# A change to a kernel

A Trainium2 kernel in raw Bass. Each change is traced through the code before it is run; then its result is given, and at the end why.

## The inputs

From the reference program:

~~~python
kernel_name = 'mk_flamingo_gated_d1_seqx_r2_793fd1'
~~~

The reference program's inputs, by name, type and shape:

~~~text
x: float32 [4, 1024, 1024]
ctx_1024: float32 [4, 1024, 512]
g_xattn: float32 [1]
g_ffn: float32 [1]
L0_xattn_in_proj_w: float32 [1024, 512]
L0_xattn_conv_w: float32 [1024, 4]
L0_xattn_conv_b: float32 [1024]
L0_xattn_x_proj_w: float32 [64, 1024]
L0_xattn_dt_proj_w: float32 [1024, 32]
L0_xattn_dt_proj_b: float32 [1024]
L0_xattn_A_log: float32 [1024, 16]
L0_xattn_D: float32 [1024]
L0_ffn_gate_w: float32 [32, 1024]
L0_ffn_gate_bias: float32 [32]
L0_ffn_w1: float32 [32, 1024, 512]
L0_ffn_w2: float32 [32, 512, 1024]
L0_ffn_w3: float32 [32, 1024, 512]
L0_ffn_shared_gate: float32 [1024, 1024]
L0_ffn_shared_up: float32 [1024, 1024]
L0_ffn_shared_down: float32 [1024, 1024]
~~~

## The kernel

This version passes the check below. Parts that the changes do not touch are left out, as marked.

~~~python
from contextlib import ExitStack
import concourse.bass as bass
from concourse import mybir
P = 128
B, L, DM = 4, 1024, 512
DI, NST, DR, DC = 1024, 16, 32, 4
H, F, FS = 1024, 512, 1024
NE, TOPK, NG, TG = 32, 4, 4, 2
CAP = 2 * (2 * 512 * TOPK // NE)
NT = B * L
SCALE, EPS = 2.0, 1e-5
ET = DI // P
KD = DM // P
KH = H // P
TT = NT // P
ST = NE * CAP // P
TPE = CAP // P
HB = 512
NEWTON = 4
ROOT = 3 + 3 * NEWTON
ROUTE = 27
# ... lines 22 to 26 left out
I32 = mybir.dt.int32
U32 = mybir.dt.uint32
AX = mybir.AxisListType.X
def after(eng, sem, value):
    if isinstance(value, int):
        if value > 0:
            eng.wait_ge(sem, value)
    else:
        assert value.min_val > 0
        eng.wait_ge(sem, value)
def turns(eng, n, body, last=False, first=1):
    for i in range(first):
        body(i)
    with eng.Fori(first, n - last) as i:
# ... lines 41 to 46 stand in the diff
    def start(self, turn):
        self.turn, self.n = turn, 0
    def end(self):
        assert self.n == self.per, (self.n, self.per)
    def then(self, ins, gate=None):
        ins.then_inc(self.sem, 1)
        self.n += 1
        self.eng.wait_ge(self.sem, self.turn * self.per + self.n)
        if gate is not None:
            self.eng.sem_inc(gate, 1)
def inverse_root(st, dve, y, var, tmp):
    st.then(dve.tensor_scalar(tmp[:, 0:1], var, EPS, None, ALU.add))
    st.then(dve.tensor_scalar(tmp[:, 1:2].bitcast(I32), tmp[:, 0:1].bitcast(I32), 1, None, ALU.arith_shift_right))
    st.then(dve.tensor_scalar(y.bitcast(I32), tmp[:, 1:2].bitcast(I32), -1.0, float(0x5F3759DF), ALU.mult, ALU.add))
    for _ in range(NEWTON):
        st.then(dve.scalar_tensor_tensor(out=tmp[:, 1:2], in0=y, scalar=y, in1=tmp[:, 0:1], op0=ALU.mult, op1=ALU.mult))
        st.then(dve.tensor_scalar(tmp[:, 1:2], tmp[:, 1:2], -0.5, 1.5, ALU.mult, ALU.add))
        st.then(dve.tensor_tensor(y, y, tmp[:, 1:2], ALU.mult))
# ... lines 65 to 71 stand in the diff
        conv_w = sb("conv_w", [P, ET, DC])
        conv_b = sb("conv_b", [P, ET])
        dt_b = sb("dt_b", [P, ET])
        a_neg = sb("a_neg", [P, ET, NST + 1])
        ctxT = sb("ctxT", [P, KD, L])
        xpad = sb("xpad", [P, 2, L + DC])
# ... lines 78 to 85 left out
        stats = sb("stats", [P, 12])
        mv = sb("mv", [P, 2])
        rstd = sb("rstd", [P, 2, 2])
        root = sb("root", [P, 2])
        psX = [ctx.enter_context(nc.psum_tensor(f"psX{i}", [P, L], F32)) for i in range(2)]
        psD = ctx.enter_context(nc.psum_tensor("psD", [DR + 2 * NST, L], F32))
        s_w = sem("p1_weights")
# ... lines 93 to 98 left out
        s_u = sem("p1_u_ready")
# ... lines 100 to 103 left out
        s_ln = sem("p1_ln_done")
# ... lines 105 to 114 left out
        s_ch = sem("p1_dve_steps")
# ... lines 116 to 119 left out
        block = ctx.enter_context(nc.Block())
# ... lines 121 to 248 left out
        def _(dve):
# ... lines 250 to 253 left out
            def batch(b):
                st.start(b)
                for et in range(ET):
# ... lines 257 to 278 left out
                    dve.scalar_tensor_tensor(out=c, in0=xpad[:, et % 2, DC - 1:DC - 1 + L],
                                             scalar=conv_w[:, et, DC - 1:DC], in1=c, op0=ALU.mult,
                                             op1=ALU.add).then_inc(s_conv, 1)
                for et in range(ET):
# ... lines 283 to 289 left out
                    dve.tensor_tensor(c, ebuf[:, et, :], c, ALU.subtract).then_inc(s_cor, 1)
                    if et >= 2:
                        after(dve, s_dl, b * ET + et - 1)
                        dve.tensor_tensor(ebuf[:, et - 2, :], rbuf[:, et - 2, :], u[:, et - 2, :],
                                          ALU.mult).then_inc(s_du, 1)
                for et in (ET - 2, ET - 1):
                    after(dve, s_dl, b * ET + et + 1)
                    dve.tensor_tensor(ebuf[:, et, :], rbuf[:, et, :], u[:, et, :], ALU.mult).then_inc(s_du, 1)
# ... lines 298 to 300 left out
        def _(pool):
            def batch(b):
                for et in range(ET):
                    after(pool, s_ln, b * ET + et + 1)
                    after(pool, s_cor, b * ET + et + 1)
                    pool.tensor_tensor(lbuf[:, et % 2, :], lbuf[:, et % 2, :], cbuf[:, et % 2, :], ALU.add).then_inc(s_lc, 1)
                    after(pool, s_lc, b * ET + et + 1)
                    pool.tensor_tensor(rbuf[:, et, :], rbuf[:, et, :], lbuf[:, et % 2, :], ALU.add).then_inc(s_dl, 1)
            turns(pool, B, batch)
# ... lines 310 to 316 stand in the diff
        gate = sb("gate2", [P, 1])
        bc = sb("bc", [P, NST, 2, L])
        ad = sb("ad", [P, 2, NST + 1])
        dl = sb("dl", [P, 2, L])
        du = sb("du", [P, 2, L])
# ... lines 322 to 329 left out
        psy = ctx.enter_context(nc.psum_tensor("psy", [P, L], F32))
        pst = ctx.enter_context(nc.psum_tensor("pst", [P, ET, P], F32))
        s_c = sem("p2_constants")
        s_gate = sem("p2_gate")
        s_bc = [sem(f"p2_bc_loaded{n}") for n in range(NST)]
# ... lines 335 to 347 left out
        block = ctx.enter_context(nc.Block())
        @block.sync
        def _(sp):
            def load(i, par):
                sp.dma_start(dl[:, par, :], dr["dl"][i]).then_inc(s_ld[par], 16)
                sp.dma_start(du[:, par, :], dr["du"][i]).then_inc(s_ld[par], 16)
                sp.dma_start(ad[:, par, :], dr["a"][i % ET]).then_inc(s_ld[par], 16)
                sp.dma_start(ut[:, par, :], dr["u"][i]).then_inc(s_ul[par], 16)
                sp.dma_start(sz[:, par, :], dr["sz"][i]).then_inc(s_ul[par], 16)
            def store(i, b, et):
                sp.dma_start(dr["x1"][b].rearrange("(t p) (e c) -> e p t c", p=P, c=P)[et],
                             xl[:, et % 2, :].rearrange("p (t c) -> p t c", c=P)).then_inc(s_xst[et % 2], 16)
# ... lines 360 to 387 left out
        def _(act):
            act.wait_ge(s_c, 32)
            act.activation(gate[:], gate[:], ACT.Tanh).then_inc(s_gate, 1)
            def pair(j):
                for par in range(2):
                    i = j * 2 + par
                    act.wait_ge(s_ld[par], j * 48 + 48)
                    for n in range(NST):
                        after(act, s_scan, i * NST + n - 1)
                        act.activation(da[n % 2][:, :], dl[:, par, :], ACT.Exp, scale=ad[:, par, n:n + 1]).then_inc(s_da, 1)
            turns(act, NU // 2, pair)
        @block.gpsimd
        def _(pool):
            def pair(j):
                for par in range(2):
                    i = j * 2 + par
                    pool.wait_ge(s_ld[par], j * 48 + 48)
                    for n in range(NST):
                        pool.wait_ge(s_bc[n], (j // (ET // 2)) * 16 + 16)
                        after(pool, s_scan, i * NST + n - 1)
                        pool.tensor_tensor(dbu[:, n % 2, :], du[:, par, :], bc[:, n, 0, :], ALU.mult).then_inc(s_dbu, 1)
            turns(pool, NU // 2, pair)
# ... lines 410 to 424 left out
            def residual(i, j, par):
                dve.wait_ge(s_xl[par], j * 16 + 16)
                dve.wait_ge(s_tr, i + 1)
                dve.tensor_tensor(xl[:, par, :], xl[:, par, :], pst[:, :, :].rearrange("p t c -> p (t c)"),
                                  ALU.add).then_inc(s_add, 1)
# ... lines 430 to 453 left out
        def _(pe):
            pe.wait_ge(s_c, 32)
            def spread(i):
                pe.wait_ge(s_t2, i + 1)
                after(pe, s_add, i)
                for t in range(L // P):
                    mm = pe.transpose(pst[:, t, :], yt[:, t * P:(t + 1) * P], ident[:])
                mm.then_inc(s_tr, 1)
            def pair(j):
                for par in range(2):
                    i = j * 2 + par
                    first = isinstance(j, int) and i == 0
                    for n in range(NST):
                        if n == 0:
                            after(pe, s_t1, i)
                        pe.wait_ge(s_hc, i * NST + n + 1)
                        for hb in range(2):
                            mm = pe.matmul(psy[:, hb * HB:(hb + 1) * HB], ident[:], hc[:, n % 2, hb * HB:(hb + 1) * HB],
                                           start=(n == 0), stop=(n == NST - 1))
                        mm.then_inc(s_ys, 1)
                        if n == 1 and not first:
# ... lines 475 to 730 stand in the diff
                scf = sc[:].rearrange("p g e -> p (g e)")
                st.then(dve.tensor_scalar(scores[:], th[:], 0.5, 0.5, ALU.mult, ALU.add))
                st.then(dve.tensor_tensor(scf, scores[:], bias[:], ALU.add), s_fence)
                for g in range(NG):
                    ins = dve.max(gm[:, g, :], sc[:, g, :])
# ... lines 736 to 752 left out
                dve.tensor_reduce(mask[:], oh[:].rearrange("p k e -> p e k"), AX, ALU.add).then_inc(s_mask, 1)
# ... lines 754 to 759 left out
            def queue(t, j, par):
                dve.wait_ge(s_pos, t + 1)
                dve.tensor_tensor(ow[:], oh[:], psR[:, NE:2 * NE].unsqueeze(1).to_broadcast([P, TOPK, NE]),
                                  ALU.mult).then_inc(s_posr, 1)
                dve.wait_ge(s_mask, t + 1)
                dve.wait_ge(s_posr, t + 1)
# ... lines 766 to 772 left out
                dve.tensor_copy(si[:, par, :], sf[:]).then_inc(s_slot, 1)
                dve.scalar_tensor_tensor(out=weights[:, bass.ds(t * TOPK, TOPK)], in0=pos[:], scalar=float(CAP), in1=w4[:],
                                         op0=ALU.is_lt, op1=ALU.mult)
                st.then(dve.tensor_copy(slots[:, bass.ds(t * TOPK, TOPK)], sf[:]))
                st.end()
            def pair(j):
# ... lines 779 to 806 stand in the diff
        raw = sb("raw", [P, 2, WN])
        wsp = sb("wsp", [P, WR, 2, WN], F32R)
        ident = sb("ident4", [P, P])
        ids = sb("ids", [P, IR], I32)
        xg = sb("xg", [P, TPE, H])
        xT = sb("xgT", [P, TPE, 2, KH, P], F32R)
        sg = sb("sg4", [P, TPE, F])
        hT = sb("hT4", [P, TPE, 2, KF, P], F32R)
        ob = sb("ob", [P, TPE, H])
        psG = [ps(f"psG4{t}", [P, F]) for t in range(TPE)]
        psU = [ps(f"psU4{t}", [P, F]) for t in range(TPE)]
        psO = [ps(f"psO4{t}", [P, HB]) for t in range(2)]
        psT = [ps(f"psT4{t}", [P, 4, P]) for t in range(2)]
        s_c = sem("p4_constants")
        s_raw = [sem(f"p4_matrix_loaded{i}") for i in range(2)]
# ... lines 822 to 824 left out
        s_whi = sem("p4_matrix_heads")
        s_wlo = sem("p4_matrix_rests")
# ... lines 827 to 829 left out
        s_g = sem("p4_gate_product")
        s_u = sem("p4_up_product")
        s_sg = sem("p4_silu")
        s_h = sem("p4_hidden")
        s_d = sem("p4_down_product")
        s_oa = sem("p4_out_first_half")
        s_ob = sem("p4_out_second_half")
        s_carry = sem("p4_pool_carry")
        block = ctx.enter_context(nc.Block())
# ... lines 839 to 921 left out
            def product(dst, lhs, rhs, done):
                for n, (l, r) in enumerate(zip(lhs, rhs)):
                    pe.matmul(dst, l[0], r[0], start=(n == 0), stop=False)
                    pe.matmul(dst, l[0], r[1], start=False, stop=False)
                    mm = pe.matmul(dst, l[1], r[0], start=False, stop=(n == len(lhs) - 1))
                mm.then_inc(done, 1)
# ... lines 928 to 1003 left out
        def _(dve):
# ... lines 1005 to 1007 left out
            def matrix_rest(e, j, x, m):
                c, slot = (3 * x + m) % 2, (3 * x + m) % WR
                dve.wait_ge(s_whi, 3 * e + m + 1)
                dve.tensor_tensor(wsp[:, slot, 1, :], raw[:, c, :], f32(wsp[:, slot, 0, :]), ALU.subtract).then_inc(s_wlo, 1)
            def out_half(e, t):
                dve.wait_ge(s_d, 4 * e + 2 * t + 2)
                after(dve, s_obst[t], e * 16)
                dve.tensor_copy(ob[:, t, HB:H], psO[1][:]).then_inc(s_ob, 1)
            def expert(e, j, x):
                last = isinstance(e, int) and e == NE - 1
# ... lines 1018 to 1021 left out
                for t in range(TPE):
                    dve.wait_ge(s_sg, TPE * e + t + 1)
                    dve.wait_ge(s_u, TPE * e + t + 1)
                    dve.tensor_tensor(sg[:, t, :], sg[:, t, :], psU[t][:], ALU.mult).then_inc(s_h, 1)
# ... lines 1026 to 1029 left out
                out_half(e, 1)
            for n in range(HEAD):
                rest("x", n // 2, n, n % 2, xT[:, n // 2, :, 4 * (n % 2):4 * (n % 2) + 4, :], None)
            matrix_rest(0, 0, 0, 0)
            matrix_rest(0, 0, 0, 1)
            turns(dve, NE // XT, four(expert), last=True)
# ... lines 1036 to 1042 stand in the diff
        si = sb("si5", [P, CR, TOPK], I32)
        s_zero = sem("p5_rows_zero")
        s_si = sem("p5_slots")
        s_y = [sem(f"p5_rows_gathered{i}") for i in range(CR)]
        s_ac = [sem(f"p5_acc_loaded{i}") for i in range(CR)]
        s_out = [sem(f"p5_out_stored{i}") for i in range(CR)]
        s_sum = sem("p5_sum_steps")
        s_carry = sem("p5_pool_carry")
        block = ctx.enter_context(nc.Block())
# ... lines 1052 to 1055 left out
                    body(j * CR + r, j, r)
            return turn
        @block.sync
        def _(sp):
            def tile(t, j, r):
                if not (isinstance(t, int) and t < 2):
# ... lines 1062 to 1068 stand in the diff
                sp.dma_start(o[t], ac[:, t % CR, :]).then_inc(s_out[t % CR], 16)
            for s in s_out:
                sp.wait_ge(s, 16 * TT // CR)
        @block.gpsimd
        def _(pool):
            pool.wait_ge(s_zero, CR)
            def tile(t, j, r):
                after(pool, s_sum, (j - 1) * CR * TOPK + (r + 1) * TOPK if not (isinstance(j, int) and j == 0) else 0)
                pool.tensor_copy(si[:, r, :], slots[:, bass.ds(t * TOPK, TOPK)]).then_inc(s_si, 1)
                pool.wait_ge(s_si, t + 1)
                pool.sem_inc(s_carry, 1)
                for k in range(TOPK):
                    pool.indirect_dma_start(y[:, r, k, :], None, dr["ob"],
                                            bass.IndirectOffsetOnAxis(ap=si[:, r, k:k + 1], axis=0),
                                            bounds_check=NE * CAP - 1, oob_is_err=False).then_inc(s_y[r], 16)
            turns(pool, TT // CR, group(tile))
        @block.vector
        def _(dve):
            for r in range(CR):
                dve.memset(y[:, r], 0.0).then_inc(s_zero, 1)
            def tile(t, j, r):
                dve.wait_ge(s_ac[r], j * 16 + 16)
                dve.wait_ge(s_y[r], j * 16 * TOPK + 16 * TOPK)
                for k in range(TOPK):
                    if k:
                        dve.wait_ge(s_sum, t * TOPK + k)
                    dve.scalar_tensor_tensor(out=ac[:, r, :], in0=y[:, r, k, :], scalar=weights[:, bass.ds(t * TOPK + k, 1)],
                                             in1=ac[:, r, :], op0=ALU.mult, op1=ALU.add).then_inc(s_sum, 1)
            turns(dve, TT // CR, group(tile))
def program(nc, io, out):
# ... lines 1099 to 1110 stand in the diff
           L0_xattn_dt_proj_w, L0_xattn_dt_proj_b, L0_xattn_A_log, L0_xattn_D, L0_ffn_gate_w, L0_ffn_gate_bias,
           L0_ffn_w1, L0_ffn_w2, L0_ffn_w3, L0_ffn_shared_gate, L0_ffn_shared_up, L0_ffn_shared_down):
    import numpy as np
    import concourse.bacc as bacc
    from concourse.bass_utils import run_bass_kernel_spmd
    per_tile = lambda v: np.ascontiguousarray(np.asarray(v).reshape(-1, P).T)
    t = lambda v: np.ascontiguousarray(np.asarray(v).T)
    arrays = dict(
# ... lines 1119 to 1122 left out
        ident=np.eye(P, dtype=np.float32), tri=np.triu(np.ones((P, P), np.float32), 1),
        iota=np.arange(NE, dtype=np.float32), lower=np.tril(np.ones((NG, NG), np.float32), -1).reshape(-1),
        tok=(np.arange(P)[:, None] + P * np.arange(2)[None, :]).astype(np.int32), gate_w=t(L0_ffn_gate_w),
        gate_b=np.asarray(L0_ffn_gate_bias), w1=np.asarray(L0_ffn_w1), w2=np.asarray(L0_ffn_w2), w3=np.asarray(L0_ffn_w3),
        w_sg=np.asarray(L0_ffn_shared_gate), w_su=np.asarray(L0_ffn_shared_up), w_sd=np.asarray(L0_ffn_shared_down))
    nc = bacc.Bacc("TRN2", target_bir_lowering=False, num_devices=1)
    io = {k: nc.dram_tensor("in_" + k, a.shape, mybir.dt.from_np(a.dtype), kind="ExternalInput").ap()
# ... lines 1130 to 1134 left out
~~~

## The check

Each version is built for the chip and then run in the instruction-level simulator with its race detector on. The run must end, and the outputs must be finite and agree with the reference within bounds. A version can fail by a data race, a semaphore race, a deadlock, NaN or inf, wrong values, a read of memory that it has not written, or a refusal by the build. The simulator fills memory that was never written with NaN and refuses most reads of bytes that still belong to an earlier tile.

## Change 1, to the kernel above

~~~diff
--- before.py
+++ after.py
@@ -41,6 +41,13 @@
         body(i)
     if last:
         body(n - 1)
+class Semaphores(list):
+    def __init__(self, nc, ctx):
+        self.nc = nc
+        ctx.callback(nc.clear_and_free_semaphores, self)
+    def __call__(self, name):
+        self.append(self.nc.alloc_semaphore(name))
+        return self[-1]
 class Steps:
     def __init__(self, eng, sem, per):
         self.eng, self.sem, self.per, self.n, self.turn = eng, sem, per, 0, 0
@@ -65,7 +72,7 @@
 def mamba_inputs(nc, io, dr):
     with ExitStack() as ctx:
         sb = lambda name, shape, dt=F32: ctx.enter_context(nc.sbuf_tensor(name, shape, dt))
-        sem = lambda name: ctx.enter_context(nc.semaphore(name))
+        sem = Semaphores(nc, ctx)
         w_in = sb("w_in", [P, KD, DI])
         w_x = sb("w_x", [P, ET, DR + 2 * NST])
         w_dt = sb("w_dt", [DR, DI])
@@ -310,7 +317,7 @@
 def selective_scan(nc, io, dr):
     with ExitStack() as ctx:
         sb = lambda name, shape, dt=F32: ctx.enter_context(nc.sbuf_tensor(name, shape, dt))
-        sem = lambda name: ctx.enter_context(nc.semaphore(name))
+        sem = Semaphores(nc, ctx)
         NU = B * ET
         HR = 4
         ident = sb("ident2", [P, P])
@@ -475,256 +482,294 @@
                             spread(i - 1)
             turns(pe, NU // 2, pair)
             spread(NU - 1)
-def route_and_shared(nc, io, dr, slots, weights):
+def shared_pass(nc, io, dr, part, slots, weights):
+    route = part == 0
     with ExitStack() as ctx:
-        sb = lambda name, shape, dt=F32: ctx.enter_context(nc.sbuf_tensor(name, shape, dt))
-        ps = lambda name, shape: ctx.enter_context(nc.psum_tensor(name, shape, F32))
-        sem = lambda name: ctx.enter_context(nc.semaphore(name))
+        nm = lambda name: f"{name}_s{part}"
+        sb = lambda name, shape, dt=F32: ctx.enter_context(nc.sbuf_tensor(nm(name), shape, dt))
+        ps = lambda name, shape: ctx.enter_context(nc.psum_tensor(nm(name), shape, F32))
+        named = Semaphores(nc, ctx)
+        sem = lambda name: named(nm(name))
         EG = NE // NG
-        FC = FS // HB
-        wg, wu = sb("wg", [P, KH, FS]), sb("wu", [P, KH, FS])
-        wd = sb("wd", [P, FS // P, H])
-        ident = sb("ident3", [P, P])
-        tri = sb("tri", [P, P])
-        ones = sb("ones3", [P, P])
-        iota = sb("iota", [P, NE])
-        lower = sb("lower", [P, NG, NG])
-        bias = sb("bias", [P, NE])
-        gw = sb("gw", [P, KH, NE])
-        gate = sb("gate3", [P, 1])
-        gate2 = sb("gate3_scaled", [P, 1])
-        tok = sb("tok", [P, 2], I32)
-        step = sb("token_step", [P, 1], I32)
-        zero = sb("zero_table", [P, NE * CAP // P], I32)
+        KF = HB // P
+        WN = KH * HB
+        raw = sb("raw", [P, 2, WN])
+        wsp = sb("wsp", [P, 3, 2, WN], F32R)
+        ident = sb("ident", [P, P])
+        gate = sb("gate", [P, 1])
         xt = sb("xt", [P, 2, H])
-        xn = sb("xn", [P, 2, H])
-        xT = sb("xT", [P, KH, P])
-        sg = sb("sg", [P, FC, HB])
-        hs = sb("hs", [P, FC, HB])
-        hT = sb("hT", [P, FS // P, P])
+        xn = sb("xn", [P, 2, H]) if route else xt
+        xT = sb("xT", [P, 2, 2, KH, P], F32R)
+        sg = sb("sg", [P, HB])
+        hT = sb("hT", [P, 2, KF, P], F32R)
         ac = sb("ac", [P, 2, H])
-        stats = sb("stats3", [P, 12])
-        mv = sb("mv3", [P, 2])
-        root = sb("root3", [P, 2])
-        rstd = sb("rstd3", [P, 1])
-        th = sb("th", [P, NE])
-        scores = sb("scores", [P, NE])
-        sc = sb("sc", [P, NG, EG])
-        gm = sb("gm", [P, NG, 8])
-        gs = sb("gs", [P, NG])
-        gt = sb("gt", [P, NG, NG])
-        eq = sb("eq", [P, NG, NG])
-        rank = sb("rank", [P, NG])
-        m8 = sb("m8", [P, 8])
-        i8 = sb("i8", [P, 8], U32)
-        idx = sb("idx", [P, TOPK])
-        oh = sb("oh", [P, TOPK, NE])
-        ow = sb("ow", [P, TOPK, NE])
-        mask = sb("mask", [P, NE])
-        run = sb("run", [P, NE])
-        w4 = sb("w4", [P, TOPK])
-        ws = sb("ws", [P, 2])
-        pos = sb("pos", [P, TOPK])
-        over = sb("over", [P, TOPK])
-        sf = sb("sf", [P, TOPK])
-        si = sb("si", [P, 2, TOPK], I32)
-        psG, psU, psR = ps("psG", [P, HB]), ps("psU", [P, HB]), ps("psR", [P, HB])
-        psO, psX, psH = ps("psO", [P, H]), ps("psXT", [P, KH, P]), ps("psH", [P, HB // P, P])
-        s_c = sem("p3_constants")
-        s_w = sem("p3_weights")
-        s_tanh = sem("p3_gate")
-        s_init = sem("p3_initialised")
-        s_tab = sem("p3_table_zero")
-        s_x = [sem(f"p3_x1_loaded{i}") for i in range(2)]
-        s_xnst = [sem(f"p3_xn_stored{i}") for i in range(2)]
-        s_acst = [sem(f"p3_acc_stored{i}") for i in range(2)]
-        s_sct = [sem(f"p3_tokens_scattered{i}") for i in range(2)]
-        s_tok = sem("p3_token_ids")
-        s_ch = sem("p3_dve_steps")
-        s_ln = sem("p3_norm_steps")
-        s_fence = sem("p3_dve_gate")
-        s_xn = sem("p3_xn")
-        s_xtr = sem("p3_xn_transposed")
-        s_xT = sem("p3_xT_copied")
-        s_lg = sem("p3_logits")
-        s_th = sem("p3_logits_tanh")
-        s_g = sem("p3_gate_product")
-        s_u = sem("p3_up_product")
-        s_sg = sem("p3_silu")
-        s_h = sem("p3_hidden")
-        s_htr = sem("p3_hidden_transposed")
-        s_hT = sem("p3_hT_copied")
-        s_d = sem("p3_down_product")
-        s_ac = sem("p3_acc")
-        s_mask = sem("p3_mask")
-        s_pos = sem("p3_positions")
-        s_posr = sem("p3_positions_read")
-        s_slot = sem("p3_slots")
-        s_carry = sem("p3_pool_carry")
+        psG, psU = ps("psG", [P, HB]), ps("psU", [P, HB])
+        psO, psX, psH = ps("psO", [P, H]), ps("psXT", [P, 2, 4, P]), ps("psH", [P, KF, P])
+        if route:
+            psR = ps("psR", [P, HB])
+            tri = sb("tri", [P, P])
+            ones = sb("ones", [P, P])
+            iota = sb("iota", [P, NE])
+            lower = sb("lower", [P, NG, NG])
+            bias = sb("bias", [P, NE])
+            gw = sb("gw", [P, KH, NE])
+            xTf = sb("xTf", [P, 2, KH, P])
+            gate2 = sb("gate_scaled", [P, 1])
+            tok = sb("tok", [P, 2], I32)
+            step = sb("token_step", [P, 1], I32)
+            zero = sb("zero_table", [P, NE * CAP // P], I32)
+            stats, mv, root, rstd = sb("stats", [P, 12]), sb("mv", [P, 2]), sb("root", [P, 2]), sb("rstd", [P, 1])
+            th, scores, sc = sb("th", [P, NE]), sb("scores", [P, NE]), sb("sc", [P, NG, EG])
+            gm, gs = sb("gm", [P, NG, 8]), sb("gs", [P, NG])
+            gt, eq, rank = sb("gt", [P, NG, NG]), sb("eq", [P, NG, NG]), sb("rank", [P, NG])
+            m8, i8, idx = sb("m8", [P, 8]), sb("i8", [P, 8], U32), sb("idx", [P, TOPK])
+            oh, ow = sb("oh", [P, TOPK, NE]), sb("ow", [P, TOPK, NE])
+            mask, run = sb("mask", [P, NE]), sb("run", [P, NE])
+            w4, ws = sb("w4", [P, TOPK]), sb("ws", [P, 2])
+            pos, over, sf = sb("pos", [P, TOPK]), sb("over", [P, TOPK]), sb("sf", [P, TOPK])
+            si = sb("si", [P, 2, TOPK], I32)
+        else:
+            x1t = sb("x1t", [P, 2, H])
+        NC = 8 if route else 2
+        s_c = sem("constants")
+        s_raw = [sem(f"matrix_loaded{i}") for i in range(2)]
+        s_whi, s_wlo = sem("matrix_heads"), sem("matrix_rests")
+        s_tanh = sem("gate_tanh")
+        s_x = [sem(f"x_loaded{i}") for i in range(2)]
+        s_acl = [sem(f"acc_loaded{i}") for i in range(2)]
+        s_xnst = [sem(f"xn_stored{i}") for i in range(2)]
+        s_acst = [sem(f"acc_stored{i}") for i in range(2)]
+        s_xn, s_xtr, s_xhi, s_xlo = sem("xn"), sem("x_transposed"), sem("x_heads"), sem("x_rests")
+        s_g, s_u, s_sg, s_h = sem("gate_product"), sem("up_product"), sem("silu"), sem("hidden")
+        s_htr, s_hhi, s_hlo = sem("hidden_transposed"), sem("hidden_heads"), sem("hidden_rests")
+        s_d, s_ac = sem("down_product"), sem("acc")
+        if route:
+            s_init, s_tab = sem("initialised"), sem("table_zero")
+            s_sct = [sem(f"tokens_scattered{i}") for i in range(2)]
+            s_tok, s_ch, s_ln, s_fence = sem("token_ids"), sem("dve_steps"), sem("norm_steps"), sem("dve_gate")
+            s_lg, s_th, s_mask, s_pos, s_posr = sem("logits"), sem("logits_tanh"), sem("mask"), sem("positions"), sem("pos_read")
+            s_slot, s_carry = sem("slots"), sem("pool_carry")
         block = ctx.enter_context(nc.Block())
         x1 = dr["x1"].rearrange("b (t p) h -> (b t) p h", p=P)
+        xnd = dr["xn"].rearrange("(t p) h -> t p h", p=P)
         def split(j, par):
             t = j * 2 + par
             return t, isinstance(t, int) and t == 0, isinstance(t, int) and t == TT - 1
         @block.sync
         def _(sp):
-            for dst, src in ((ident[:], io["ident"]), (tri[:], io["tri"]), (iota[:], io["iota"].partition_broadcast(P)),
-                             (lower[:].rearrange("p a b -> p (a b)"), io["lower"].partition_broadcast(P)),
-                             (bias[:], io["gate_b"].partition_broadcast(P)), (tok[:], io["tok"]),
-                             (gw[:], io["gate_w"].rearrange("(k p) e -> p k e", p=P)),
-                             (gate[:], io["g_f"].partition_broadcast(P))):
+            consts = [(ident[:], io["ident"]), (gate[:], io["g_f"].partition_broadcast(P))]
+            if route:
+                consts += [(tri[:], io["tri"]), (iota[:], io["iota"].partition_broadcast(P)),
+                           (lower[:].rearrange("p a b -> p (a b)"), io["lower"].partition_broadcast(P)),
+                           (bias[:], io["gate_b"].partition_broadcast(P)), (tok[:], io["tok"]),
+                           (gw[:], io["gate_w"].rearrange("(k p) e -> p k e", p=P))]
+            for dst, src in consts:
                 sp.dma_start(dst, src).then_inc(s_c, 16)
-            sp.dma_start(xt[:, 0, :], x1[0]).then_inc(s_x[0], 16)
-            for dst, src in ((wg, io["w_sg"]), (wu, io["w_su"]), (wd, io["w_sd"])):
-                sp.dma_start(dst[:], src.rearrange("(k p) f -> p k f", p=P)).then_inc(s_w, 16)
-            sp.wait_ge(s_init, 1)
-            sp.dma_start(dr["tab"].rearrange("(p s) o -> p (s o)", p=P), zero[:]).then_inc(s_tab, 16)
+            def load(t, par):
+                sp.dma_start(xt[:, par, :], x1[t] if route else xnd[t]).then_inc(s_x[par], 16)
+            def store(t, par):
+                sp.dma_start(dr["acc"][t] if route else dr["acc2"][t], ac[:, par, :]).then_inc(s_acst[par], 16)
+            load(0, 0)
+            cols = slice(part * HB, (part + 1) * HB)
+            for m, src in enumerate((io["w_sg"][:, cols], io["w_su"][:, cols], io["w_sd"][cols, :])):
+                if m == 2:
+                    sp.wait_ge(s_wlo, 1)
+                sp.dma_start(raw[:, m % 2, :].rearrange("p (k f) -> p k f", k=KF if m == 2 else KH),
+                             src.rearrange("(k p) f -> p k f", p=P)).then_inc(s_raw[m % 2], 16)
+            if route:
+                sp.wait_ge(s_init, 1)
+                sp.dma_start(dr["tab"].rearrange("(p s) o -> p (s o)", p=P), zero[:]).then_inc(s_tab, 16)
             def pair(j):
                 for par in range(2):
                     t, first, last = split(j, par)
-                    after(sp, s_ac, t)
                     if not last:
-                        sp.dma_start(xt[:, 1 - par, :], x1[t + 1]).then_inc(s_x[1 - par], 16)
+                        after(sp, s_xn if route else s_xtr, t)
+                        load(t + 1, 1 - par)
+                    if route:
+                        sp.wait_ge(s_xn, t + 1)
+                        sp.dma_start(xnd[t], xn[:, par, :]).then_inc(s_xnst[par], 16)
                     if not first:
-                        sp.dma_start(dr["acc"][t - 1], ac[:, 1 - par, :]).then_inc(s_acst[1 - par], 16)
-                    sp.wait_ge(s_xn, t + 1)
-                    sp.dma_start(dr["xn"].rearrange("(t p) h -> t p h", p=P)[t], xn[:, par, :]).then_inc(s_xnst[par], 16)
+                        sp.wait_ge(s_ac, t)
+                        store(t - 1, 1 - par)
+                    if not route:
+                        after(sp, s_acst[par], j * 16)
+                        sp.dma_start(ac[:, par, :], dr["acc"][t]).then_inc(s_acl[par], 16)
+                        sp.dma_start(x1t[:, par, :], x1[t]).then_inc(s_acl[par], 16)
             turns(sp, TT // 2, pair, last=True)
             sp.wait_ge(s_ac, TT)
-            sp.dma_start(dr["acc"][TT - 1], ac[:, 1, :]).then_inc(s_acst[1], 16)
-            for s in (*s_xnst, *s_acst):
+            store(TT - 1, 1)
+            for s in (*(s_xnst if route else ()), *s_acst):
                 sp.wait_ge(s, 16 * TT // 2)
-        @block.gpsimd
-        def _(pool):
-            pool.memset(ones[:], 1.0)
-            pool.memset(run[:], 0.0)
-            pool.memset(step[:], 2 * P)
-            pool.memset(zero[:], 0).then_inc(s_init, 1)
-            pool.wait_ge(s_tab, 16)
-            pool.wait_ge(s_c, 128)
+        if route:
+            @block.gpsimd
+            def _(pool):
+                pool.memset(ones[:], 1.0)
+                pool.memset(run[:], 0.0)
+                pool.memset(step[:], 2 * P)
+                pool.memset(zero[:], 0).then_inc(s_init, 1)
+                pool.wait_ge(s_tab, 16)
+                pool.wait_ge(s_c, 16 * NC)
+                def pair(j):
+                    for par in range(2):
+                        t, first, last = split(j, par)
+                        if not (isinstance(j, int) and j == 0):
+                            pool.wait_ge(s_sct[par], j * 16 * TOPK)
+                            pool.tensor_tensor(tok[:, par:par + 1], tok[:, par:par + 1], step[:], ALU.add).then_inc(s_tok, 1)
+                            pool.wait_ge(s_tok, t - 1)
+                        pool.wait_ge(s_slot, t + 1)
+                        pool.sem_inc(s_carry, 1)
+                        for k in range(TOPK):
+                            pool.indirect_dma_start(dr["tab"], bass.IndirectOffsetOnAxis(ap=si[:, par, k:k + 1], axis=0),
+                                                    tok[:, par:par + 1], None, bounds_check=NE * CAP - 1,
+                                                    oob_is_err=False).then_inc(s_sct[par], 16)
+                turns(pool, TT // 2, pair)
+                for s in s_sct:
+                    pool.wait_ge(s, 16 * TOPK * TT // 2)
+        @block.tensor
+        def _(pe):
+            pe.wait_ge(s_c, 16 * NC)
+            if route:
+                pe.wait_ge(s_init, 1)
+            def x_transpose(t, par, j):
+                if route:
+                    pe.wait_ge(s_xn, t + 1)
+                else:
+                    pe.wait_ge(s_x[par], j * 16 + 16)
+                after(pe, s_xlo, 2 * t)
+                for k in range(KH):
+                    mm = pe.transpose(psX[:, k // 4, k % 4, :], xn[:, par, k * P:(k + 1) * P], ident[:])
+                mm.then_inc(s_xtr, 1)
+            def product(dst, lhs, rhs, done):
+                for n, (l, r) in enumerate(zip(lhs, rhs)):
+                    pe.matmul(dst, l[0], r[0], start=(n == 0), stop=False)
+                    pe.matmul(dst, l[0], r[1], start=False, stop=False)
+                    mm = pe.matmul(dst, l[1], r[0], start=False, stop=(n == len(lhs) - 1))
+                if done is not None:
+                    mm.then_inc(done, 1)
+            def up(dst, m, par, done):
+                product(dst[:], [[xT[:, par, c, k, :] for c in range(2)] for k in range(KH)],
+                        [[wsp[:, m, c, k * HB:(k + 1) * HB] for c in range(2)] for k in range(KH)], done)
+            def down(t):
+                pe.wait_ge(s_hlo, t + 1)
+                after(pe, s_ac, t)
+                for hb in range(H // HB):
+                    product(psO[:, hb * HB:(hb + 1) * HB], [[hT[:, c, k, :] for c in range(2)] for k in range(KF)],
+                            [[wsp[:, 2, c, k * H + hb * HB:k * H + (hb + 1) * HB] for c in range(2)] for k in range(KF)],
+                            s_d if hb else None)
             def pair(j):
                 for par in range(2):
                     t, first, last = split(j, par)
-                    if not (isinstance(j, int) and j == 0):
-                        pool.wait_ge(s_sct[par], j * 16 * TOPK)
-                        pool.tensor_tensor(tok[:, par:par + 1], tok[:, par:par + 1], step[:], ALU.add).then_inc(s_tok, 1)
-                        pool.wait_ge(s_tok, t - 1)
-                    pool.wait_ge(s_slot, t + 1)
-                    pool.sem_inc(s_carry, 1)
-                    for k in range(TOPK):
-                        pool.indirect_dma_start(dr["tab"], bass.IndirectOffsetOnAxis(ap=si[:, par, k:k + 1], axis=0),
-                                                tok[:, par:par + 1], None, bounds_check=NE * CAP - 1,
-                                                oob_is_err=False).then_inc(s_sct[par], 16)
-            turns(pool, TT // 2, pair)
-            for s in s_sct:
-                pool.wait_ge(s, 16 * TOPK * TT // 2)
-        @block.tensor
-        def _(pe):
-            pe.wait_ge(s_c, 128)
-            pe.wait_ge(s_init, 1)
-            def x_transpose(t, par):
-                pe.wait_ge(s_xn, t + 1)
-                after(pe, s_xT, 2 * t)
-                for k in range(KH):
-                    mm = pe.transpose(psX[:, k, :], xn[:, par, k * P:(k + 1) * P], ident[:])
-                mm.then_inc(s_xtr, 1)
-            def product(dst, w, c, done):
-                for k in range(KH):
-                    mm = pe.matmul(dst[:], xT[:, k, :], w[:, k, c * HB:(c + 1) * HB], start=(k == 0), stop=(k == KH - 1))
-                mm.then_inc(done, 1)
-            def h_transpose(t, c):
-                pe.wait_ge(s_h, FC * t + c + 1)
-                after(pe, s_hT, FC * t + c)
-                for k in range(HB // P):
-                    mm = pe.transpose(psH[:, k, :], hs[:, c, k * P:(k + 1) * P], ident[:])
-                mm.then_inc(s_htr, 1)
-            def tile(t, par, last):
-                pe.wait_ge(s_xT, 2 * t + 2)
-                after(pe, s_posr, t)
-                for k in range(KH):
-                    mm = pe.matmul(psR[:, 0:NE], xT[:, k, :], gw[:, k, :], start=(k == 0), stop=(k == KH - 1))
-                mm.then_inc(s_lg, 1)
-                if isinstance(t, int) and t == 0:
-                    pe.wait_ge(s_w, 48)
-                for c in range(FC):
-                    after(pe, s_sg, FC * t + c)
-                    product(psG, wg, c, s_g)
-                    if c:
-                        h_transpose(t, c - 1)
-                    after(pe, s_h, FC * t + c)
-                    product(psU, wu, c, s_u)
-                pe.wait_ge(s_mask, t + 1)
-                pe.matmul(psR[:, NE:2 * NE], tri[:], mask[:], start=True, stop=False)
-                pe.matmul(psR[:, NE:2 * NE], ones[:], run[:], start=False, stop=True).then_inc(s_pos, 1)
-                if not last:
-                    x_transpose(t + 1, 1 - par)
-                h_transpose(t, FC - 1)
-                pe.wait_ge(s_hT, FC * t + FC)
-                after(pe, s_ac, t)
-                for hb in range(H // HB):
-                    for k in range(FS // P):
-                        mm = pe.matmul(psO[:, hb * HB:(hb + 1) * HB], hT[:, k, :], wd[:, k, hb * HB:(hb + 1) * HB],
-                                       start=(k == 0), stop=(k == FS // P - 1))
-                mm.then_inc(s_d, 1)
+                    pe.wait_ge(s_xlo, 2 * t + 2)
+                    if route:
+                        after(pe, s_posr, t)
+                        for k in range(KH):
+                            mm = pe.matmul(psR[:, 0:NE], xTf[:, par, k, :], gw[:, k, :], start=(k == 0), stop=(k == KH - 1))
+                        mm.then_inc(s_lg, 1)
+                    if first:
+                        pe.wait_ge(s_wlo, 3)
+                    after(pe, s_sg, t)
+                    up(psG, 0, par, s_g)
+                    if not first:
+                        down(t - 1)
+                    if not last:
+                        x_transpose(t + 1, 1 - par, j + par)
+                    after(pe, s_h, t)
+                    up(psU, 1, par, s_u)
+                    if route:
+                        pe.wait_ge(s_mask, t + 1)
+                        pe.matmul(psR[:, NE:2 * NE], tri[:], mask[:], start=True, stop=False)
+                        pe.matmul(psR[:, NE:2 * NE], ones[:], run[:], start=False, stop=True).then_inc(s_pos, 1)
+                    pe.wait_ge(s_h, t + 1)
+                    after(pe, s_hlo, t)
+                    for k in range(KF):
+                        mm = pe.transpose(psH[:, k, :], sg[:, k * P:(k + 1) * P], ident[:])
+                    mm.then_inc(s_htr, 1)
+            x_transpose(0, 0, 0)
+            turns(pe, TT // 2, pair, last=True)
+            down(TT - 1)
+        @block.scalar
+        def _(act):
+            act.wait_ge(s_c, 16 * NC)
+            act.activation(gate[:], gate[:], ACT.Tanh).then_inc(s_tanh, 1)
+            def x_head(t, par):
+                act.wait_ge(s_xtr, t + 1)
+                after(act, s_u, t - 1)
+                for hb in range(2):
+                    ks = slice(4 * hb, 4 * hb + 4)
+                    act.activation(xT[:, par, 0, ks, :], psX[:, hb], ACT.Copy).then_inc(s_xhi, 1)
+                    if route:
+                        act.activation(xTf[:, par, ks, :], psX[:, hb], ACT.Copy).then_inc(s_xhi, 1)
             def pair(j):
                 for par in range(2):
                     t, first, last = split(j, par)
-                    tile(t, par, last)
-            x_transpose(0, 0)
-            turns(pe, TT // 2, pair, last=True)
-        @block.scalar
-        def _(act):
-            act.wait_ge(s_c, 128)
-            act.activation(gate[:], gate[:], ACT.Tanh).then_inc(s_tanh, 1)
-            def x_copy(t):
-                act.wait_ge(s_xtr, t + 1)
-                after(act, s_u, FC * t)
-                for hb in range(2):
-                    act.activation(xT[:, 4 * hb:4 * hb + 4, :], psX[:, 4 * hb:4 * hb + 4, :], ACT.Copy).then_inc(s_xT, 1)
-            def h_copy(t, c):
-                act.wait_ge(s_htr, FC * t + c + 1)
-                after(act, s_d, t)
-                act.activation(hT[:, 4 * c:4 * c + 4, :], psH[:, :, :], ACT.Copy).then_inc(s_hT, 1)
-            def pair(j):
-                for par in range(2):
-                    t, first, last = split(j, par)
-                    act.wait_ge(s_lg, t + 1)
-                    after(act, s_ch, t * ROUTE)
-                    act.activation(th[:], psR[:, 0:NE], ACT.Tanh, scale=0.5).then_inc(s_th, 1)
-                    for c in range(FC):
-                        act.wait_ge(s_g, FC * t + c + 1)
-                        after(act, s_h, FC * (t - 1) + c + 1 if not first else 0)
-                        act.activation(sg[:, c, :], psG[:], ACT.Silu).then_inc(s_sg, 1)
-                        if c:
-                            h_copy(t, c - 1)
+                    if route:
+                        act.wait_ge(s_lg, t + 1)
+                        after(act, s_ch, t * ROUTE)
+                        act.activation(th[:], psR[:, 0:NE], ACT.Tanh, scale=0.5).then_inc(s_th, 1)
+                    act.wait_ge(s_g, t + 1)
+                    after(act, s_htr, t)
+                    act.activation(sg[:], psG[:], ACT.Silu).then_inc(s_sg, 1)
+                    if not first and route:
+                        scaled_out(t - 1, j - (par == 0), 1 - par)
                     if not last:
-                        x_copy(t + 1)
-                    h_copy(t, FC - 1)
-            x_copy(0)
-            turns(act, TT // 2, pair, last=True)
+                        x_head(t + 1, 1 - par)
+                    act.wait_ge(s_htr, t + 1)
+                    after(act, s_d, t)
+                    act.activation(hT[:, 0], psH[:], ACT.Copy).then_inc(s_hhi, 1)
+            def scaled_out(t, j, par):
+                act.wait_ge(s_d, t + 1)
+                after(act, s_acst[par], j * 16)
+                act.activation(ac[:, par, :], psO[:], ACT.Copy, scale=gate[:, 0:1]).then_inc(s_ac, 1)
+            x_head(0, 0)
+            for m in range(3):
+                act.wait_ge(s_raw[m % 2], 16 * (m // 2 + 1))
+                act.activation(wsp[:, m, 0, :], raw[:, m % 2, :], ACT.Copy).then_inc(s_whi, 1)
+            act.wait_ge(s_tanh, 1)
+            turns(act, TT // 2, pair, last=True, first=2)
+            if route:
+                scaled_out(TT - 1, TT // 2 - 1, 1)
         @block.vector
         def _(dve):
-            st = Steps(dve, s_ch, ROUTE)
-            ln = Steps(dve, s_ln, ROOT + 2)
-            def norm(t, par, first):
+            f32 = lambda ap: ap.bitcast(F32)
+            XH = 4 if route else 2
+            def x_rest(t, par):
+                for hb in range(2):
+                    ks = slice(4 * hb, 4 * hb + 4)
+                    dve.wait_ge(s_xhi, XH * t + XH // 2 * (hb + 1))
+                    dve.tensor_tensor(xT[:, par, 1, ks, :], psX[:, hb], f32(xT[:, par, 0, ks, :]), ALU.subtract)\
+                        .then_inc(s_xlo, 1)
+            def h_rest(t):
+                dve.wait_ge(s_hhi, t + 1)
+                dve.tensor_tensor(hT[:, 1], psH[:], f32(hT[:, 0]), ALU.subtract).then_inc(s_hlo, 1)
+            def multiply(t):
+                dve.wait_ge(s_sg, t + 1)
+                dve.wait_ge(s_u, t + 1)
+                dve.tensor_tensor(sg[:], sg[:], psU[:], ALU.mult).then_inc(s_h, 1)
+            def add_halves(t, j, par):
+                dve.wait_ge(s_d, t + 1)
+                dve.wait_ge(s_acl[par], j * 32 + 32)
+                dve.scalar_tensor_tensor(out=x1t[:, par, :], in0=psO[:], scalar=gate[:, 0:1], in1=x1t[:, par, :],
+                                         op0=ALU.mult, op1=ALU.add).then_inc(s_xn, 1)
+                dve.wait_ge(s_xn, t + 1)
+                dve.tensor_tensor(ac[:, par, :], ac[:, par, :], x1t[:, par, :], ALU.add).then_inc(s_ac, 1)
+            dve.wait_ge(s_c, 16 * NC)
+            dve.wait_ge(s_tanh, 1)
+            if route:
+                st = Steps(dve, s_ch, ROUTE)
+                ln = Steps(dve, s_ln, ROOT + 2)
+            def norm(t, j, par):
                 ln.start(t)
                 after(dve, s_xn, t)
-                dve.wait_ge(s_x[par], (t // 2) * 16 + 16)
+                dve.wait_ge(s_x[par], j * 16 + 16)
                 dve.bn_stats(stats[:, 0:6], xt[:, par, 0:HB])
                 ln.then(dve.bn_stats(stats[:, 6:12], xt[:, par, HB:H]), s_fence)
                 ln.then(dve.bn_aggr(mv[:], stats[:]))
                 inverse_root(ln, dve, rstd[:], mv[:, 1:2], root)
-                if not first:
-                    dve.wait_ge(s_xtr, t - 1)
-                    dve.wait_ge(s_xnst[par], (t // 2) * 16)
-                ins = dve.tensor_scalar(xn[:, par, :], xt[:, par, :], mv[:, 0:1], rstd[:], ALU.subtract, ALU.mult)
-                ins.then_inc(s_xn, 1)
+                after(dve, s_xtr, t - 1)
+                after(dve, s_xnst[par], j * 16)
+                dve.tensor_scalar(xn[:, par, :], xt[:, par, :], mv[:, 0:1], rstd[:], ALU.subtract,
+                                  ALU.mult).then_inc(s_xn, 1)
                 ln.end()
-            def residual(t, par):
-                dve.wait_ge(s_d, t + 1)
-                after(dve, s_acst[par], (t // 2) * 16)
-                dve.scalar_tensor_tensor(out=ac[:, par, :], in0=psO[:], scalar=gate[:, 0:1], in1=xt[:, par, :],
-                                         op0=ALU.mult, op1=ALU.add).then_inc(s_ac, 1)
             def choose(t):
                 st.start(t)
                 dve.wait_ge(s_th, t + 1)
@@ -779,28 +824,35 @@
                 for par in range(2):
                     t, first, last = split(j, par)
                     if not first:
-                        residual(t - 1, 1 - par)
+                        h_rest(t - 1)
+                    if route:
+                        if not last:
+                            norm(t + 1, j + par, 1 - par)
+                        choose(t)
+                    elif not first:
+                        add_halves(t - 1, j - (par == 0), 1 - par)
                     if not last:
-                        norm(t + 1, 1 - par, first)
-                    choose(t)
-                    for c in range(FC):
-                        dve.wait_ge(s_sg, FC * t + c + 1)
-                        dve.wait_ge(s_u, FC * t + c + 1)
-                        after(dve, s_htr, FC * (t - 1) + c + 1 if not first else 0)
-                        dve.tensor_tensor(hs[:, c, :], sg[:, c, :], psU[:], ALU.mult).then_inc(s_h, 1)
-                    queue(t, j, par)
-            dve.wait_ge(s_c, 128)
-            dve.wait_ge(s_tanh, 1)
-            dve.wait_ge(s_init, 1)
-            dve.tensor_scalar(gate2[:], gate[:], SCALE, None, ALU.mult)
-            norm(0, 0, True)
-            turns(dve, TT // 2, pair, last=True, first=2)
-            residual(TT - 1, 1)
+                        x_rest(t + 1, 1 - par)
+                    multiply(t)
+                    if route:
+                        queue(t, j, par)
+            if route:
+                dve.wait_ge(s_init, 1)
+                dve.tensor_scalar(gate2[:], gate[:], SCALE, None, ALU.mult)
+                norm(0, 0, 0)
+            x_rest(0, 0)
+            for m in range(3):
+                dve.wait_ge(s_whi, m + 1)
+                dve.tensor_tensor(wsp[:, m, 1, :], raw[:, m % 2, :], f32(wsp[:, m, 0, :]), ALU.subtract).then_inc(s_wlo, 1)
+            turns(dve, TT // 2, pair, last=True)
+            h_rest(TT - 1)
+            if not route:
+                add_halves(TT - 1, TT // 2 - 1, 1)
 def experts(nc, io, dr):
     with ExitStack() as ctx:
         sb = lambda name, shape, dt=F32: ctx.enter_context(nc.sbuf_tensor(name, shape, dt))
         ps = lambda name, shape: ctx.enter_context(nc.psum_tensor(name, shape, F32))
-        sem = lambda name: ctx.enter_context(nc.semaphore(name))
+        sem = Semaphores(nc, ctx)
         KF = F // P
         WN = KH * F
         IR, WR, XT = 4, 4, 4
@@ -1036,7 +1088,7 @@
 def combine(nc, io, dr, out, slots, weights):
     with ExitStack() as ctx:
         sb = lambda name, shape, dt=F32: ctx.enter_context(nc.sbuf_tensor(name, shape, dt))
-        sem = lambda name: ctx.enter_context(nc.semaphore(name))
+        sem = Semaphores(nc, ctx)
         CR = 4
         y = sb("y", [P, CR, TOPK, H])
         ac = sb("ac5", [P, CR, H])
@@ -1062,7 +1114,7 @@
                     sp.wait_ge(s_sum, (t - 2) * TOPK + TOPK)
                     sp.dma_start(o[t - 2], ac[:, (r - 2) % CR, :]).then_inc(s_out[(r - 2) % CR], 16)
                 after(sp, s_out[r], j * 16)
-                sp.dma_start(ac[:, r, :], dr["acc"][t]).then_inc(s_ac[r], 16)
+                sp.dma_start(ac[:, r, :], dr["acc2"][t]).then_inc(s_ac[r], 16)
             turns(sp, TT // CR, group(tile))
             for t in (TT - 2, TT - 1):
                 sp.wait_ge(s_sum, t * TOPK + TOPK)
@@ -1099,12 +1151,13 @@
     dt = lambda name, shape, t=F32: nc.dram_tensor(name, shape, t, kind="Internal").ap()
     dr = {k: dt("scratch_" + k, s) for k, s in dict(
         a=(ET, P, NST + 1), x1=(B, L, H), u=(B * ET, P, L), dl=(B * ET, P, L), du=(B * ET, P, L), sz=(B * ET, P, L),
-        bc=(B, NST, 2, L), xn=(NT, H), acc=(TT, P, H), ob=(NE * CAP, H)).items()}
+        bc=(B, NST, 2, L), xn=(NT, H), acc=(TT, P, H), acc2=(TT, P, H), ob=(NE * CAP, H)).items()}
     dr["tab"] = dt("scratch_tab", (NE * CAP, 1), I32)
     mamba_inputs(nc, io, dr)
     selective_scan(nc, io, dr)
     with (nc.sbuf_tensor("slots", [P, TT * TOPK], I32) as slots, nc.sbuf_tensor("weights", [P, TT * TOPK], F32) as weights):
-        route_and_shared(nc, io, dr, slots, weights)
+        shared_pass(nc, io, dr, 0, slots, weights)
+        shared_pass(nc, io, dr, 1, slots, weights)
         experts(nc, io, dr)
         combine(nc, io, dr, out, slots, weights)
 def kernel(x, ctx_1024, g_xattn, g_ffn, L0_xattn_in_proj_w, L0_xattn_conv_w, L0_xattn_conv_b, L0_xattn_x_proj_w,
~~~

### Trace

1. The diff, hunk by hunk.
- `Semaphores`: a list that allocates on call and clears and frees everything in one exit callback. `mamba_inputs`, `selective_scan`, `experts` and `combine` switch `sem` to it.
- `route_and_shared` becomes `shared_pass(part)`, run twice over 512 FS columns each. Weights and activations are split into F32R head and rest (`raw`, `wsp`, `xT`, `hT`). `sg` is single, `x1t` exists only in part 1, and `xn` is `xt` in part 1. Semaphores are renamed, the SP, PE, ACT and DVE programs are rewritten, and the Pool program is put under `if route:`.
- The DVE `pair` is reordered, with `h_rest`, `x_rest` and `add_halves` new.
- `combine` loads `acc2`; `program` adds `acc2` and the two calls.

2. Semaphores. Is the list filled when it is cleared? `ctx.callback(nc.clear_and_free_semaphores, self)` passes the list object, so at exit it holds every name. It is registered before the tensors and `Block`, so in LIFO order it runs after the block has ended. The builder's barrier around the clear is not printed. Constant DMAs are awaited (`16 * NC`), as are matrix loads (by ACT) and stores (final SP waits). NC=8 matches 2+6 constants; NC=2 matches part 1.

3. Space. WN=8*512=4096. Bytes per partition in part 0: `raw` 32768, `wsp` 98304, `ident` 512, `xt` 8192, `xn` 8192, `xT` 16384, `sg` 2048, `hT` 4096, `ac` 8192, giving 178688. Add slots and weights 1024, tri and ones 1024, gw 1024, `xTf` 8192 and under 4 KiB of small tiles: about 193 KB, roughly 189 KiB. The Trainium skill's SBUF page gives about 208 KiB usable. PSUM: psG 1, psU 1, psO 2, psX 2, psH 1, psR 1 = 8 banks, an exact fit in the eight banks the PSUM page states. Part 1 drops psR.

4. Weights. `raw[0]` is reloaded for m=2 after `sp.wait_ge(s_wlo, 1)`. DVE's rest 0 follows `s_whi` 1, so both readers are finished. ACT waits `s_raw[0]`≥16, `s_raw[1]`≥16, `s_raw[0]`≥32, matching the loads. PE waits `s_wlo` 3 before the first product. For m=2, 512x1024 is laid as k=4, f=1024, and `k * H + hb * HB` indexes that.

5. Is `xT` overwritten while in use? `x_head(T)` waits `s_u`≥T-1, so tile T-2, the last user of that half, has finished its up product. The psR and psG matmuls precede it on PE, and the tensor-engine page says MATMULs complete in program order. `x_rest(T)` waits `s_xhi` at 4T+2 and 4T+4 in part 0 (two copies per half), and 2T+1 and 2T+2 in part 1. So DVE reads a psX bank only after ACT has left it. PE rewrites psX after `s_xlo`≥2T. At T=31 DVE waits 126 and 128, the last count ACT makes. `xTf` is covered by the same 4T+4. Closed.

6. The single `sg`, psG, psU, psH, `hT`. Silu(t) waits `s_htr`≥t, so the transposes of t-1 have read `sg`. G(t) waits `s_sg`≥t, U(t) waits `s_h`≥t, and the psH write waits `s_hlo`≥t. The ACT write of `hT[:,0]` waits `s_d`≥t, and DVE's `hT[:,1]` follows `s_hhi`. `down(t)` waits `s_hlo`≥t+1 and `s_ac`≥t, so psO is free. No PSUM bank has two engines at once.

7. Route part, trips. t=0: SP loads x1[0]; DVE norms; PE transposes; ACT does `x_head(0,0)` then three heads; DVE does `x_rest(0,0)` then three rests. PE makes logits 0 and G(0). At t=0 DVE runs norm(1) with `s_x[1]`≥16, while SP's load(1) needs no wait.
Middle t=10: SP loads 11 after `s_xn`≥10, so norm(9) has finished with `xt[1]`. It stores xn 10 and then waits `s_ac`≥10. ACT makes that in iteration 10 by `scaled_out(9,4,1)`, after `s_d`≥10 from PE's `down(9)`, which needs only `h_rest(9)` at the head of DVE's iteration. Norm(11) waits `s_xtr`≥10 and `s_xnst[1]`≥80: five stores, tiles 1..9. No cycle.
Is there a cycle through x_rest before multiply? `x_rest(11)` needs ACT's `x_head(11)`, which needs PE's transpose of 11, placed before U(10). U(10) needs `s_h`≥10, from the previous iteration. PE then waits `s_mask`, made in `choose(10)` before that. Closed.
Last: `down(31)` needs DVE's trailing `h_rest(31)`; ACT's `scaled_out(31,15,1)` waits `s_acst[1]`≥240, fifteen stores; SP stores 31.

8. Assertion in `after`: does any dynamic value reach zero? ACT's `scaled_out(t-1, j-1, 1)` gives `(j-1)*16`, zero at j=1. ACT uses `first=2`, so the dynamic j starts at 2 and the minimum is 16. DVE's `add_halves` calls `wait_ge` directly with `j*32+32`; at j-1=0 that is 32, valid with `first=1`. Others have t≥2 in loops. Closed.

9. Part 1. `xn` is `xt`, so PE must wait for the load itself: `s_x[par] >= j*16+16`, called with `j + par`, gives index j for t+1 odd and j+1 for even. SP loads t+1 after `s_xtr`≥t, so the earlier reader of that slot is done.
`ac[par]` and `x1t[par]` load after `s_ac`≥t (add for t-2 finished, as was t-1) and `s_acst[par]`≥j*16 (store of t-2 landed). `s_acl` takes 32 per tile and its full total is awaited, so the DMA page's shared-semaphore warning does not bite: the next pair is issued only after the add it feeds.
Deadlock? SP at t waits `s_ac`≥t, from `add_halves(t-1)` in DVE's trip t, needing `down(t-1)` and loads issued at SP's trip t-1. PE's transpose of t+1 needs load t+1, issued at the head of SP's trip t. No cycle. `x1t` is written, then `dve.wait_ge(s_xn, t + 1)` precedes its read, which the VectorE page requires.

10. Values. Part 0 leaves `gate*shared_a` in acc; part 1 forms x1+`gate*shared_b` and adds acc. acc2 is therefore the old acc, and `combine` reads it. The residual removed from part 0 reappears through `x1t`. Logits still use exact fp32 `xTf`. Head plus rest drops only the rest-times-rest term.

11. Operands. Every subtraction has one PSUM input. Products pair F32R with F32R; transposes pair fp32 `sg` or `xn` with fp32 `ident`. ACT Copy with `scale=gate[:, 0:1]` is within scale pointers per the ScalarE page, and ACT waits `s_tanh`. The part 0 residual and its waits are gone, and `xt` reload depends only on `s_xn`, its remaining reader. The hidden middle of `choose` and `queue` is untouched; its names all remain in the route branch.

12. Forecast: no fault found. The riskiest new access is the psX and `xT` reuse across ACT, DVE and PE, closed by `after(act, s_u, t - 1)` with `after(pe, s_xlo, 2 * t)`. The remaining doubt is the unprinted behaviour of the bulk semaphore clear. The version should pass.

Verdict before the run: it passes the check (chance of passing: 82 in 100).

### Result

The version failed with a semaphore race.

~~~text
SemaphoreRace: SP (I-2367) increments semaphore 100:p2_constants from 0 to 16 but is not ordered after Pool (I-2363), which cleared it: on hardware the increment may land before that and be discarded.
~~~

## Trying a fix

Semaphore 100, `p2_constants`, belongs to `selective_scan`. SP's I-2367 raises it from 0 to 16, likely a constant load at the head of its sync program. Pool's I-2363 is the clear, likely issued by `clear_and_free_semaphores` as `mamba_inputs` exits, which frees number 100 for the next phase. `ctx.callback(nc.clear_and_free_semaphores, self)` set this off: it runs after the old block has ended, so nothing printed makes SP wait for Pool's clear, and a late clear can discard the 16. The replaced line entered `nc.semaphore(name)` per name, and that version passes. The repair must order every engine's next phase behind the bulk clear. An all-engine barrier registered before the clear callback runs after it by LIFO. In `Semaphores` it covers every phase, both `shared_pass` calls included.

~~~diff
--- before.py
+++ after.py
@@ -45,4 +45,5 @@
     def __init__(self, nc, ctx):
         self.nc = nc
+        ctx.callback(nc.all_engine_barrier)
         ctx.callback(nc.clear_and_free_semaphores, self)
     def __call__(self, name):
~~~

At each exit the block ends, Pool clears the list, and then all engines meet, so SP's increment to 16 comes after the clear. The barrier waits on no name in the list and adds no tensor. Two risks remain: the builder's barrier call is not among the printed lines, and the run stopped in phase two, so `shared_pass` has not yet been exercised. A recount of its waits and counts shows no second fault. Chance of passing: 85 in 100.

The patched version passed the check.

The run confirms that the barrier after the bulk clear cures the race, and that the builder accepts the call; the patched version was not run on a chip. Taking the increment for a constant load was a guess at left-out lines, and what `clear_and_free_semaphores` and `nc.all_engine_barrier` issue is not printed. Every phase exit now holds all engines, so one without a reused semaphore can no longer enter the next phase ahead of Pool's clear. After `combine` no further phase needs that order.

## Why change 1 failed

The deciding rule, that an increment of a reused semaphore must be ordered after its clear, comes from the message. The Trainium skill's architecture page supports it: engines run in parallel and synchronise only through semaphores. A chip could be harmed too: a lost increment leaves a `wait_ge(s_c, 32)` unsatisfied, likely a hang (not run). Before, `ctx.enter_context(nc.semaphore(name))` stood in place of the bulk clear, and that version passes; what it does on exit is not printed.

The trace in hindsight. Step 2 went wrong. It checked only one side of the clear: "in LIFO order it runs after the block has ended". It then wrote "The builder's barrier around the clear is not printed", assuming a barrier after the clear that no line supplies. Asking which instruction orders the first increment of `selective_scan` after the clear would have found none. Step 12 named the clear as the remaining doubt, yet forecast a pass.

Step 9's reason for `ac[par]` holds: `add_halves(t-2)` is covered by SP's `sp.wait_ge(s_ac, t)`, and the store by `s_acst[par]`. Step 7's claim that `down(9)` "needs only `h_rest(9)`" leaves out `after(pe, s_ac, t)`; that wait is met by `scaled_out(8)` one trip earlier, so no cycle follows.

Step 11's "Every subtraction has one PSUM input" is too broad: the weight rests subtract `wsp` from `raw`, both in SBUF. That breaks no rule, since the PSUM page allows a VectorE instruction at most one PSUM tensor input. The patched version passed with all of `shared_pass` as the change wrote it.

To carry over. When a change replaces how semaphores are cleared and freed between phases, check both sides of the clear: the last waits and increments before it, and an order after it, by a barrier or another wait, for every engine that increments or waits on a reused number.
